# A change to a kernel

A Trainium2 kernel in Tile for eight cores. Each change is traced through the code before it is run; then its result is given, and at the end why.

## The inputs

From the reference program:

~~~python
kernel_name = 'mk_conv_preact_d2_conv_nhwc192_68cd6d'
~~~

The reference program's inputs, by name, type and shape, before any split over the cores:

~~~text
x: bfloat16 [8, 96, 96, 192]
L0_conv_W_in: bfloat16 [192, 384]
L0_conv_b_in: bfloat16 [384]
L0_conv_conv_w: bfloat16 [384, 1, 3, 3]
L0_conv_ln_g: bfloat16 [384]
L0_conv_ln_b: bfloat16 [384]
L0_conv_W_out: bfloat16 [384, 192]
L0_conv_b_out: bfloat16 [192]
L1_conv_dw_kernel: bfloat16 [7, 7, 1, 192]
L1_conv_dw_bias: bfloat16 [192]
L1_conv_ln_gamma: bfloat16 [192]
L1_conv_ln_beta: bfloat16 [192]
L1_conv_w0: bfloat16 [192, 768]
L1_conv_b0: bfloat16 [768]
L1_conv_w1: bfloat16 [768, 192]
L1_conv_b1: bfloat16 [192]
L1_conv_gamma: bfloat16 [192]
~~~

## The kernel

This version passes the check below. Parts that the changes do not touch are left out, as marked.

~~~python
import math
from concourse import mybir, masks
from concourse.libnrt import ArmIdentity
from concourse.kernels.custom_comms.operand import get_peer_info
AL = mybir.AluOpType
AF = mybir.ActivationFunctionType
BF = mybir.dt.bfloat16
F32 = mybir.dt.float32
I32 = mybir.dt.int32
AX = mybir.AxisListType
H = 96
C = 192
C2 = 384
NB = 12
NB7 = 24
DEC = 0.6
NT = 5
ORDERED = {mybir.EngineType.PE, mybir.EngineType.Activation, mybir.EngineType.DVE, mybir.EngineType.Pool}
RB = 14
TPH = [5, 5, 5, 5, 4]
def input_shard_spec():
    return {"x": (("core_a", "core_b", "hbm"), None, None, None)}
def compute(tc, nc, ins, emit):
# ... lines 24 to 29 left out
    ):
        xh = bp.tile([96, 96, C], BF, name="xh", offset=0)
        xw = bp.tile([96, 96, C], BF, name="xw", offset=37248)
        z = [bp.tile([97, 98, 98], BF, name=f"z{i}", offset=74496 + 19232 * i) for i in range(2)]
        for a, b in ((0, 20), (20, 45), (45, 70), (70, 96)):
            sp.dma_start(out=xh[:, a:b], in_=x[:, a:b, :])
        Win = bp.tile([96, 2, C2], BF, name="Win", offset=131648)
        sp.dma_start(out=Win[:], in_=ins["L0_conv_W_in"][:, :].rearrange("(h p) d -> p h d", h=2))
        bin_ = bp.tile([97, C2], BF, name="bin_", offset=133184)
        sp.dma_start(out=bin_[96:97, :], in_=ins["L0_conv_b_in"][:].unsqueeze(0))
        kraw = bp.tile([128, NB, 9], BF, name="kraw", offset=136224)
        for g in range(4):
            sp.dma_start(out=kraw[32 * g:32 * g + 32], in_=ins["L0_conv_conv_w"][:, 0, :, :].rearrange("(b c) u v -> c b (u v)", c=32))
        brow = bp.tile([96, C], BF, name="brow", offset=136448)
# ... lines 44 to 51 left out
        ident = cp.tile([128, 128], BF, name="ident")
        masks.make_identity(nc, ident[:])
        identf = cp.tile([128, 128], F32, name="identf")
        dve.tensor_copy(identf[:], ident[:])
        di = bp.tile([96, 98], I32, name="di", offset=129984)
        df = bp.tile([96, 98], F32, name="df", offset=130400)
        ee = bp.tile([96, 98], F32, name="ee", offset=130816)
        eq = bp.tile([96, 98], F32, name="eq", offset=131232)
        MW = cp.tile([96, 98], BF, name="MW")
        MH = cp.tile([96, 99], BF, name="MH")
# ... lines 62 to 70 left out
        ri = cp.tile([128, 48], I32, name="ri")
        rf = cp.tile([128, 48], F32, name="rf")
        Et = cp.tile([128, 48], F32, name="Et")
        Eb = cp.tile([128, 48], F32, name="Eb")
# ... lines 75 to 79 left out
        mask32 = cp.tile([128, 32], F32, name="mask32")
        dve.tensor_reduce(mask32[:], ident[:].rearrange("p (g c) -> p c g", c=32), AX.X, AL.add)
        mask8 = cp.tile([128, 8], F32, name="mask8")
        dve.tensor_reduce(mask8[:], ident[:].rearrange("p (g c) -> p c g", c=8), AX.X, AL.add)
        A8 = cp.tile([128, 16, 8], F32, name="A8")
        dve.tensor_copy(A8[:], mask8[:].unsqueeze(1).broadcast_to((128, 16, 8)))
        A8b = cp.tile([8, 128], BF, name="A8b")
        dve.tensor_copy(A8b[:].rearrange("p (s c) -> p s c", c=8), A8[0:8])
        bo4 = cp.tile([128, 32], BF, name="bo4")
# ... lines 89 to 91 left out
        G6 = cp.tile([96, 16, 6], F32, name="G6")
        pool.memset(G6[:], 1.0)
        pool.affine_select(out=G6[:], in_=G6[:], compare_op=AL.is_ge, fill=0.0, base=0, pattern=[[-6, 16], [0, 6]], channel_multiplier=1)
        pool.affine_select(out=G6[:], in_=G6[:], compare_op=AL.is_ge, fill=0.0, base=5, pattern=[[6, 16], [0, 6]], channel_multiplier=-1)
        ones = cp.tile([128, 128], BF, name="ones")
        dve.memset(ones[:], 1.0)
        mhalf = cp.tile([128, 16], F32, name="mhalf")
        pool.memset(mhalf[:], -0.5)
        def rsqrt_eps(out, var, eps, n):
            pool.tensor_scalar(var, var, 0.0, eps, AL.max, AL.add)
            pool.tensor_tensor(out, var, mhalf[:out.shape[0], :n], AL.pow)
        kp3 = cp.tile([128, NB, 4, 4], BF, name="kp3")
        dve.memset(kp3[:], 0.0)
        for pi in range(2):
            for pj in range(2):
                g = 2 * pi + pj
                dve.tensor_copy(kp3[32 * g:32 * g + 32, :, 1 - pi:4 - pi, 1 - pj:4 - pj],
                                kraw[32 * g:32 * g + 32].rearrange("p b (u v) -> p b u v", u=3))
        Wc = cp.tile([128, NB, C], BF, name="Wc")
        gl = cp.tile([128, NB], BF, name="gl")
# ... lines 112 to 114 left out
        Wo = bp.tile([128, 3, C], BF, name="Wo", offset=127680)
        sp.dma_start(out=Wo[:], in_=ins["L0_conv_W_out"][:, :].rearrange("(b c) d -> c b d", c=128))
        lnb = cp.tile([128, 3], BF, name="lnb")
        sp.dma_start(out=lnb[:], in_=ins["L0_conv_ln_b"][:].rearrange("(b c) -> c b", c=128))
        rows = cp.tile([1, 4, C], BF, name="rows")
# ... lines 120 to 122 left out
        k49 = bp.tile([49, C], BF, name="k49", offset=129600)
        sp.dma_start(out=k49[:], in_=ins["L1_conv_dw_kernel"][:, :, :, :].rearrange("a b o c -> (a b o) c"))
        dwb8 = cp.tile([8, NB7], BF, name="dwb8")
        sp.dma_start(out=dwb8[:], in_=ins["L1_conv_dw_bias"][:].rearrange("(c b) -> c b", c=8))
        w0 = cp.tile([96, 2, 768], BF, name="w0")
        sp.dma_start(out=w0[:], in_=ins["L1_conv_w0"][:, :].rearrange("(h p) d -> p h d", h=2))
        lg1 = cp.tile([96, 2], BF, name="lg1")
        sp.dma_start(out=lg1[:], in_=ins["L1_conv_ln_gamma"][:].rearrange("(h p) -> p h", h=2))
        lb1 = cp.tile([96, 2], BF, name="lb1")
        sp.dma_start(out=lb1[:], in_=ins["L1_conv_ln_beta"][:].rearrange("(h p) -> p h", h=2))
        b0 = cp.tile([128, 6], BF, name="b0")
        sp.dma_start(out=b0[:], in_=ins["L1_conv_b0"][:].rearrange("(m p) -> p m", p=128))
        w1 = cp.tile([128, 6, C], BF, name="w1")
        sp.dma_start(out=w1[:], in_=ins["L1_conv_w1"][:, :].rearrange("(m p) d -> p m d", p=128))
        W1 = bp.tile([128, NB, 2, 2, 2, 2, 32], BF, name="W1", offset=148416)
# ... lines 138 to 146 left out
        Wp = bp.tile([97, 2, C2], BF, name="Wp", offset=146496)
        bo_full = cp.tile([128, C], BF, name="bo_full")
        b1_full = cp.tile([128, C], BF, name="b1_full")
        dwb = cp.tile([128, NB7], F32, name="dwb")
        b0p = cp.tile([128, 6], F32, name="b0p")
        D4 = bp.tile([128, NB7, 180], BF, name="D4", offset=136896)
        kpad = bp.tile([96, 2, 225], BF, name="kpad", offset=145536)
        xTb = bp.tile([97, 2, 4, 98], BF, name="xTb", offset=133952)
        q4 = cp.tile([128, NB, 4, 48], BF, name="q4")
        Pb = bp.tile([128, NB, 4, 49], BF, name="Pb", offset=112960)
        KPS = NB7 * 225 + 64
        kscr = nc.dram_tensor("kscr", [8 * KPS], BF)
        dsc = cp.tile([128, 4], F32, name="dsc")
# ... lines 160 to 168 left out
        ):
            def ps():
                return pp.tile([128, 512], F32, name="b")
            g_ = gp.tile([96, 2, 96], F32, name="g")
            ssum = bp.tile([96, 2, 96], F32, name="ssum", offset=137632)
            ind = bp.tile([96, 98], BF, name="ind", offset=136896)
            zrow = bp.tile([98, 98], BF, name="zrow", offset=137216)
# ... lines 176 to 182 left out
            for w0_ in range(0, 96, 5):
                n = min(5, 96 - w0_)
                for hf in range(2):
                    zt = zp.tile([98, 5, 99], F32, name="zt")
# ... lines 187 to 198 left out
            def wpass(h0):
                n = min(5, 96 - h0)
                for hf in range(2):
                    zt = zp.tile([98, 5, 99], F32, name="zt")
# ... lines 203 to 214 left out
            corrE = [bp.tile([128, 48, 48], BF, name=f"corrE{i}", offset=118464 + 4608 * i) for i in range(2)]
            for i in range(2):
                pool.memset(corrE[i][:], 0.0)
            st1 = cp.tile([96, 2, 2], F32, name="st1")
            junk = bp.tile([97, 97], F32, name="junk", offset=135520)
# ... lines 220 to 225 left out
            mu1 = cp.tile([96, 2], F32, name="mu1")
            v1 = cp.tile([96, 2], F32, name="v1")
            r1 = cp.tile([96, 2], F32, name="r1")
            tb1 = cp.tile([96, 2], BF, name="tb1")
# ... lines 230 to 293 left out
        mixed = [bp.tile([128, NB, 2, TPH[t], 48], BF, name=f"mixed{t}", offset=moff[t]) for t in range(NT)]
        W4off = [[118464 + 6144 * b for b in range(3)], [0, 6144, 12288], [18432, 24576, 30720]]
        W4 = [[bp.tile([128, NB7, 128], BF, name=f"W4_{a}{b}", offset=W4off[a][b]) for b in range(3)] for a in range(3)]
        def build_W4(eng, a, k0=0, k1=24):
            for k in range(k0, k1):
                b, c = k // 8, k % 8
                o = W4[a][b][:].rearrange("p k (i j c) -> p k i j c", i=4, j=4)[:, :, :, :, c]
                i_ = D4[:].rearrange("p k (x y) -> p k x y", x=12)[:, :, 4 * a:4 * a + 4, 4 * b:4 * b + 4]
                if eng is act:
                    act.activation(o, i_, AF.Copy, scale=mask8[:, c:c + 1])
                else:
                    eng.tensor_scalar(o, i_, mask8[:, c:c + 1], None, AL.mult)
        with (
            tc.psum_pool(name="bps", bufs=5) as pp,
            tc.psum_pool(name="acc", bufs=1) as ap_,
        ):
            S1 = ap_.tile([128, 480], F32, name="S1")
            S2 = ap_.tile([128, 480], F32, name="S2")
            SZ = ap_.tile([64, 480], F32, name="SZ")
            def ps():
                return pp.tile([128, 512], F32, name="b")
            def prep0():
                pool.memset(kpad[:], 0.0)
                for hf in range(2):
                    t_ = ps()
# ... lines 319 to 322 left out
                zt64 = cp.tile([8, 64], BF, name="zt64")
# ... lines 324 to 330 left out
            def prep1():
                t_ = ps()
                lnbb = bp.tile([128, 3, 128], BF, name="lnbb", offset=128832)
# ... lines 334 to 341 left out
                gfull = cp.tile([128, C], BF, name="gfull")
# ... lines 343 to 347 left out
                t_ = ps()
                pe.matmul(t_[:, :NB7], A8b[:], dwb8[:], start=True, stop=True)
                dve.tensor_copy(dwb[:], t_[:, :NB7])
                t_ = ps()
                for m in range(6):
                    for hf in range(2):
                        pe.matmul(t_[:, m:m + 1], w0[:, hf, 128 * m:128 * m + 128], lb1[:, hf:hf + 1], start=hf == 0, stop=hf == 1)
                dve.tensor_tensor(b0p[:], t_[:, :6], b0[:], AL.add)
                lg1f = cp.tile([96, 2], F32, name="lg1f")
                dve.tensor_copy(lg1f[:], lg1[:])
                for hf in range(2):
                    dve.tensor_scalar(w0[:, hf], w0[:, hf], lg1f[:, hf:hf + 1], None, AL.mult)
            def prep2():
                for k in range(0, NB, 3):
                    dve.tensor_tensor(Wc[:, k:k + 3], Wc[:, k:k + 3], gl[:, k:k + 3].unsqueeze(2).broadcast_to((128, 3, C)), AL.mult)
            def prep3():
                t_ = ps()
                for kb in range(NB):
                    pe.matmul(t_[:, :C], ones[:], Wc[:, kb], start=kb == 0, stop=kb == NB - 1)
                cm = cp.tile([128, C], F32, name="cm")
                dve.tensor_single_scalar(cm[:], t_[:, :C], 1.0 / (4 * C2), AL.mult)
                for k in range(0, NB, 3):
                    dve.tensor_tensor(Wc[:, k:k + 3], Wc[:, k:k + 3], cm[:].unsqueeze(1).broadcast_to((128, 3, C)), AL.subtract)
            corrs = [bp.tile([128, 48, 48], BF, name=f"corr{i}", offset=64960 + 4608 * i) for i in range(2)]
            def corr_of(kb):
                return (corrE if kb < 2 else corrs)[kb % 2]
            def load_xp(t):
                nph = TPH[t]
                M = nph * 24
                if t in (2, 3):
                    xp = bp.tile([120, 16, C], BF, name="xp", offset=145536, bufs=2)
                else:
                    xp = sm.tile([120, 16, C], BF, name="ost", bufs=2)
                for ph in range(nph):
                    h0 = 4 * (5 * t + ph)
                    sp.dma_start(
                        out=xp[24 * ph:24 * ph + 24].rearrange("p (d e) c -> p d (e c)", d=4),
                        in_=x[h0:h0 + 4].rearrange("d (w e) c -> w d (e c)", e=4),
                    )
                (dve if t < 3 else pool).tensor_tensor(xp[:M], xp[:M], bo_full[:M].unsqueeze(1).broadcast_to((M, 16, C)), AL.add)
                xps[t] = xp
            xps = {}
            def do_corr(kb):
                co = corr_of(kb)
                R = RB
                bc = lambda ap, n, ax: ap
                def outer(o, e, e0, n1, q, q0, n2):
                    pool.tensor_tensor(o, e[:, e0:e0 + n1].unsqueeze(2).broadcast_to((128, n1, n2)),
                                       q[:, q0:q0 + n2].unsqueeze(1).broadcast_to((128, n1, n2)), AL.mult)
                def outer2(o, q, q0, n1, e, e0, n2):
                    pool.tensor_tensor(o, q[:, q0:q0 + n1].unsqueeze(2).broadcast_to((128, n1, n2)),
                                       e[:, e0:e0 + n2].unsqueeze(1).broadcast_to((128, n1, n2)), AL.mult)
# ... lines 400 to 404 left out
                tmp = sm.tile([128, 4, RB, RB], BF, name="ctmp")
# ... lines 406 to 408 left out
            def do_proj(kb):
                Pq = bp.tile([128, 49, 49], BF, name="Pq", offset=55296, bufs=2)
# ... lines 411 to 422 left out
            def do_conv(kb, Pq):
                co = corr_of(kb)
                sqs = []
                for t in range(NT):
                    nph = TPH[t]
                    t_ = ps()
                    N = nph * 48
# ... lines 430 to 438 left out
                    sq = sm.tile([128, 480], BF, name="sq", bufs=6)
# ... lines 440 to 442 left out
            def do_stats(kb, sqs):
                def one(S, qd, src):
                    pe.matmul(S[32 * qd:32 * qd + 32, :src.shape[1]], bo4[:], src, start=kb == 0, stop=kb == NB - 1,
                              tile_position=(0, 32 * qd), skip_group_check=True)
                mf = [mixed[t][:, kb].rearrange("p i r s -> p (i r s)") for t in range(NT)]
                for t in range(4):
                    one(S1, t, mf[t])
                one(SZ, 0, mf[4])
                for t in range(4):
                    one(S2, t, sqs[t][:])
                one(SZ, 1, sqs[4][:, :384])
# ... lines 454 to 473 left out
            m_ = bp.tile([128, 480], F32, name="lnm", offset=76416)
            v_ = bp.tile([128, 480], F32, name="lnv", offset=78336)
            act.activation(m_[:], S1[:], AF.Square, scale=1.0 / C2)
            dve.scalar_tensor_tensor(v_[:], S2[:], 1.0 / C2, m_[:], AL.mult, AL.subtract)
            m4 = bp.tile([32, 384], F32, name="lnm4", offset=81792)
            v4 = bp.tile([32, 384], F32, name="lnv4", offset=83328)
            act.activation(m4[:], SZ[0:32, :384], AF.Square, scale=1.0 / C2)
            dve.scalar_tensor_tensor(v4[:], SZ[32:64, :384], 1.0 / C2, m4[:], AL.mult, AL.subtract)
        x1 = bp.tile([120, NT, NB7, 16, 8], BF, name="x1", offset=55296)
        xhp = bp.tile([128, NB7, 26, 26], BF, name="xhp", offset=86016)
        rT = cp.tile([120, NT, 4, 4], F32, name="rT")
        gst = cp.tile([128, 2, 4, NT], F32, name="gst")
        def to_patches(t, j, t_, last):
            nph = TPH[t]
            M = nph * 24
            tv = t_[:].bitcast(BF)[:, :720].rearrange("p (k m) -> p k m", k=6)
            for k in range(6):
                pe.transpose(tv[:, k, :M], x1[:M, t, 6 * j + k].rearrange("p s c -> p (s c)"), ident[:M, :M])
            xv = xhp[:, 6 * j:6 * j + 6, 1 + 5 * t:1 + 5 * t + nph, 1:25]
            tr = tv[:, :, :M].rearrange("p k (r s) -> p k r s", s=24)
            if last:
                dve.tensor_scalar(xv, tr, 1.0, 0.0, AL.mult, AL.add, accum_out=gst[:, 0, j, t:t + 1])
            else:
                act.activation(xv, tr, AF.Copy, accum_out=gst[:, 0, j, t:t + 1])
            jk = sm.tile([128, 6, 120], BF, name="jk", bufs=2)
            act.activation(jk[:, :, :M], tv[:, :, :M], AF.Square, accum_out=gst[:, 1, j, t:t + 1])
        with (
            tc.psum_pool(name="cps", bufs=6) as pp,
            tc.psum_pool(name="ctp", bufs=2) as tp,
            tc.manual_schedule(engines=ORDERED),
        ):
            def ps():
                return pp.tile([128, 512], F32, name="b")
            def pt2():
                return tp.tile([128, 512], F32, name="tp")
            def wout(t, i, j, banks):
                M = TPH[t] * 24
                for kb in range(NB):
                    for g in range(4):
                        mf = mixed[t][32 * g:32 * g + 32, kb, i].rearrange("p r s -> p (r s)")
                        pe.matmul(banks[g][:M, j * 256:j * 256 + C], mf[:, j:j + 2 * M - 1:2],
                                  Wc[32 * g:32 * g + 32, kb, :], start=kb == 0, stop=kb == NB - 1,
                                  tile_position=(32 * g, 0))
            tbk = [ps(), ps(), pt2(), pt2()]
            for t in range(NT):
                src, base = (v_, 32 * (t % 4)) if t < 4 else (v4, 0)
                nph = TPH[t]
                M = nph * 24
                t_ = tbk[t % 4]
                for i in range(2):
                    for j in range(2):
                        o = 16 * (t // 4) + (i * 2 + j) * 4
                        s0 = i * nph * 48 + j
                        pe.matmul(t_[:M, o:o + 4], src[base:base + 4, s0:s0 + 2 * M - 1:2],
                                  identf[base:base + 4, base:base + 4], start=True, stop=True)
            for t in range(NT):
                M = TPH[t] * 24
                o = 16 * (t // 4)
                dve.tensor_scalar(rT[:M, t].rearrange("p a g -> p (a g)"), tbk[t % 4][:M, o:o + 16], 0.0, 1e-5, AL.max, AL.add)
            for a, b, M in ((0, 4, 120), (4, 5, 96)):
                act.activation(rT[:M, a:b], rT[:M, a:b], AF.Sqrt)
                dve.reciprocal(rT[:M, a:b], rT[:M, a:b])
            for t in range(NT):
                M = TPH[t] * 24
                xp = xps[t]
                for i in range(2):
                    banks = [ps() for g in range(4)]
                    for j in range(2):
                        wout(t, i, j, banks)
                        if t:
                            to_patches(t - 1, 2 * i + j, pt2(), False)
                    for j in range(2):
                        for g in range(4):
                            po, pj = 1 - g // 2, 1 - g % 2
                            pos = (2 * i + po) * 4 + 2 * j + pj
                            dve.scalar_tensor_tensor(
                                x1[:M, t, :, pos, :].rearrange("p b c -> p c b"),
                                banks[g][:M, j * 256:j * 256 + C].rearrange("p (c b) -> p c b", c=8),
                                rT[:M, t, i * 2 + j, g:g + 1],
                                xp[:M, pos, :].rearrange("p (c b) -> p c b", c=8), AL.mult, AL.add)
                    if t == 0 and i == 0:
                        dve.memset(xhp[:, :, 0, :], 0.0)
                        dve.memset(xhp[:, :, 25, :], 0.0)
                        dve.memset(xhp[:, :, 1:25, 0:26:25], 0.0)
                if t + 2 < NT:
                    load_xp(t + 2)
                for a, b in (((1, 0),), ((1, 1), (1, 2)), ((2, 0), (2, 1)), ((2, 2),), ())[t]:
                    build_W4(pool, a, 8 * b + 6, 8 * b + 8)
                    build_W4(dve, a, 8 * b, 8 * b + 4)
                    build_W4(act, a, 8 * b + 4, 8 * b + 6)
        with (
            tc.psum_pool(name="dconv", bufs=2) as pc,
            tc.psum_pool(name="dtb", bufs=1) as pt,
            tc.psum_pool(name="dmisc", bufs=3) as pm,
            tc.manual_schedule(engines=ORDERED),
        ):
            yc = bp.tile([128, NB7, 120], BF, name="yc", offset=49152)
            yb = bp.tile([120, 16, C], BF, name="yb", offset=148416)
            def conv(t, b0_, b1_):
                nph = TPH[t]
                M = nph * 24
                for b4 in range(b0_, b1_):
                    cps = pc.tile([128, 512], F32, name="cps")
                    cv = cps[:, :480].rearrange("p (k m) -> p k m", k=4)
                    for k in range(4):
                        blk = 4 * b4 + k
                        for a in range(3):
                            for b in range(3):
                                pe.matmul(cv[:, k, :M], W4[a][b][:, blk, :],
                                          xhp[:, blk, 5 * t + a:5 * t + a + nph, b:b + 24],
                                          start=a + b == 0, stop=a + b == 4)
                    dve.tensor_tensor(yc[:, 4 * b4:4 * b4 + 4, :M], cv[:, :, :M],
                                      dwb[:, 4 * b4:4 * b4 + 4].unsqueeze(2).broadcast_to((128, 4, M)), AL.add)
            todo = []
            rate = [4]
            warm = cp.tile([1, 1], F32, name="warm")
            flipped = [0]
            scaled = [0]
            def pump(n):
                for _ in range(n):
                    if not todo or flipped[0] < todo[0][0]:
                        return
                    todo.pop(0)[1]()
            def back(t):
                M = TPH[t] * 24
                tb = pt.tile([128, NB7, 16, 8], BF, name="tb")
                for blk in range(NB7):
                    pe.transpose(tb[:M, blk].rearrange("p s c -> p (s c)"), yc[:, blk, :M], ident[:])
                bs = sm.tile([120, 16, 6], F32, name="bs")
                mean = sm.tile([120, 16], F32, name="mean")
                var = sm.tile([120, 16], F32, name="var")
                rs = sm.tile([120, 16], F32, name="rs")
                nm = sm.tile([120, 16], F32, name="nm")
                split = t in (0, NT - 1)
                def stat(q):
                    dve.bn_stats(bs[:M, q, :], tb[:M, :, q, :])
                def finish():
                    dve.tensor_tensor(mean[:M], bs[:M, :, 1], bs[:M, :, 4], AL.subtract)
                    dve.tensor_tensor(var[:M], mean[:M], mean[:M], AL.mult)
                    dve.tensor_tensor(mean[:M], bs[:M, :, 1], bs[:M, :, 4], AL.add)
                    dve.scalar_tensor_tensor(var[:M], var[:M], 48.0, bs[:M, :, 2], AL.mult, AL.add)
                    dve.tensor_single_scalar(mean[:M], mean[:M], 0.5, AL.mult)
                    dve.tensor_tensor(var[:M], var[:M], bs[:M, :, 5], AL.add)
                    dve.tensor_single_scalar(var[:M], var[:M], 1.0 / C, AL.mult)
                    if t == 0:
                        dve.tensor_scalar(var[:M], var[:M], 0.0, 1e-6, AL.max, AL.add)
                        act.activation(rs[:M], var[:M], AF.Sqrt)
                        dve.reciprocal(rs[:M], rs[:M])
                        act.activation(warm[:], ident[:1, :1], AF.Gelu)
                    else:
                        rsqrt_eps(rs[:M], var[:M], 1e-6, 16)
                    pool.tensor_tensor(x1[:M, t], x1[:M, t],
                                       b1_full[:M].rearrange("p (b c) -> p b c", c=8).unsqueeze(2).broadcast_to((M, NB7, 16, 8)), AL.add)
                def shift():
                    dve.scalar_tensor_tensor(nm[:M], mean[:M], -1.0, rs[:M], AL.mult, AL.mult)
                def scale(q):
                    o = yb[:M, 15 - q, :].rearrange("p (c b) -> p c b", c=8)
                    i_ = tb[:M, :, q, :].rearrange("p b c -> p c b")
                    if split and q % 2:
                        act.activation(o, i_, AF.Identity, bias=nm[:M, q:q + 1], scale=rs[:M, q:q + 1])
                    else:
                        dve.tensor_scalar(o, i_, mean[:M, q:q + 1], rs[:M, q:q + 1], AL.subtract, AL.mult)
                    scaled[0] += 1
                todo.extend([(0, lambda q=q: stat(q)) for q in range(16)])
                todo.append((0, finish))
                if split:
                    todo.append((0, shift))
                todo.extend([(4 * t + (15 - q) // 4 - 3, lambda q=q: scale(q)) for q in range(15, -1, -1)])
            def flip(t, p4):
                M = TPH[t] * 24
                while scaled[0] < 16 * t + 4 * p4 + 4:
                    pump(1)
                flipped[0] += 1
                yT = bp.tile([96, 2, 4, 120], BF, name="yT", offset=41472, bufs=4)
                t_ = pm.tile([128, 512], F32, name="m")
                tv = t_[:].bitcast(BF)[:, :960].rearrange("p (h s m) -> p h s m", h=2, s=4)
                for hf in range(2):
                    for s in range(4):
                        pe.transpose(tv[:96, hf, s, :M], yb[:M, 4 * p4 + s, 96 * hf:96 * hf + 96], ident[:M, :M])
                act.activation(yT[:, :, :, :M], tv[:96, :, :, :M], AF.Copy)
                return yT
            def mlp1(t, p4, yT):
                M = TPH[t] * 24
                hT = bp.tile([128, 6, 4, 120], BF, name="hT", offset=136896, bufs=2)
                for m in range(6):
                    t_ = pm.tile([128, 512], F32, name="m")
                    tv = t_[:, :480].rearrange("p (s m) -> p s m", s=4)
                    for hf in range(2):
                        pe.matmul(tv[:, :, :M], w0[:, hf, 128 * m:128 * m + 128], yT[:, hf, :, :M],
                                  start=hf == 0, stop=hf == 1)
                    act.activation(hT[:, m, :, :M], tv[:, :, :M], AF.Gelu, bias=b0p[:, m:m + 1])
                return hT
            def mlp2(t, p4, ost, hT):
                M = TPH[t] * 24
                for s2 in range(2):
                    t_ = pm.tile([128, 512], F32, name="m")
                    tv = t_[:, :384].rearrange("p (s c) -> p s c", s=2)
                    for s in range(2):
                        for m in range(6):
                            pe.matmul(tv[:M, s, :], hT[:, m, 2 * s2 + s, :M], w1[:, m, :], start=m == 0, stop=m == 5)
                    p0 = 4 * p4 + 2 * s2
                    dve.tensor_tensor(ost[:M, p0:p0 + 2, :].rearrange("p s (c b) -> p s c b", c=8),
                                      tv[:M].rearrange("p s (c b) -> p s c b", c=8),
                                      x1[:M, t, :, p0:p0 + 2, :].rearrange("p b s c -> p s c b"), AL.add)
                    pump(rate[0])
            S4 = cp.tile([128, 4, 2], F32, name="S4")
            mu2 = cp.tile([128, 4], F32, name="mu2")
            v2 = cp.tile([128, 4], F32, name="v2")
            r2 = cp.tile([128, 4], F32, name="r2")
            t2 = cp.tile([128, 4], F32, name="t2")
            def pm_():
                return pm.tile([128, 512], F32, name="m")
            for j in range(4):
                t_ = pm_() if j < 3 else pc.tile([128, 512], F32, name="cps")
                to_patches(NT - 1, j, t_, True)
            dve.tensor_reduce(S4[:].rearrange("p j s -> p s j"), gst[:], AX.X, AL.add)
            t_ = pm_()
            pe.matmul(t_[:, :8], A8[:].rearrange("p a b -> p (a b)"), S4[:].rearrange("p j s -> p (j s)"), start=True, stop=True)
            gv = t_[:, :8].rearrange("p (j s) -> p s j", s=2)
            dve.tensor_single_scalar(mu2[:], gv[:, 0], inv, AL.mult)
            dve.tensor_tensor(v2[:], mu2[:], mu2[:], AL.mult)
            dve.scalar_tensor_tensor(v2[:], gv[:, 1], inv, v2[:], AL.mult, AL.subtract)
            dve.tensor_scalar(v2[:], v2[:], 0.0, 1e-5, AL.max, AL.add)
            act.activation(r2[:], v2[:], AF.Sqrt)
            dve.reciprocal(r2[:], r2[:])
            dve.scalar_tensor_tensor(t2[:], mu2[:], -1.0, r2[:], AL.mult, AL.mult)
            for j in range(4):
                v = xhp[:, 6 * j:6 * j + 6, 1:8, 1:25]
                dve.tensor_scalar(v, v, r2[:, j:j + 1], t2[:, j:j + 1], AL.mult, AL.add)
                if j > 1:
                    conv(0, j - 2, j - 1)
            for j in range(4):
                v = xhp[:, 6 * j:6 * j + 6, 8:25, 1:25]
                act.activation(v, v, AF.Identity, scale=r2[:, j:j + 1], bias=t2[:, j:j + 1])
            conv(0, 2, 6)
            back(0)
            pump(8)
            for b4 in range(6):
                conv(1, b4, b4 + 1)
                pump(8)
                if b4 == 4:
                    yts = [flip(0, 0), flip(0, 1)]
            hT = mlp1(0, 0, yts.pop(0))
            for n in range(4 * NT):
                t, p4 = n // 4, n % 4
                nph = TPH[t]
                M = nph * 24
                last = t == NT - 1
                rate[0] = 3 if t + 2 < NT else 5
                if p4 == 0:
                    ost = sm.tile([120, 16, C], BF, name="ost", bufs=2)
                    if not last:
                        back(t + 1)
                        pump(8)
                nx = mlp1((n + 1) // 4, (n + 1) % 4, yts.pop(0)) if n + 1 < 4 * NT else None
                mlp2(t, p4, ost, hT)
                hT = nx
                if p4 < 3 and t + 2 < NT:
                    for b4 in (2 * p4, 2 * p4 + 1):
                        conv(t + 2, b4, b4 + 1)
                        pump(rate[0])
                if n + 2 < 4 * NT:
                    yts.append(flip((n + 2) // 4, (n + 2) % 4))
                if last:
                    emit(t, ost, nph, M, p4, p4 + 1)
                elif p4 % 2:
                    emit(t, ost, nph, M, p4 - 1, p4 + 1)
def kernel(tc, ins, outs):
    nc = tc.nc
    out = outs[0]
    pieces = [(t, d, d + 2) for t in range(NT - 1) for d in (0, 2)] + [(NT - 1, d, d + 1) for d in range(4)]
    stages = {(t, a): nc.dram_tensor(f"stage{t}{a}", [8, TPH[t], b - a, 96, 192], BF) for t, a, b in pieces}
    pid = nc.sync.partition_id()
    is0 = nc.sync.snap(pid == 0)
    n_arm = 128
    at = {ArmIdentity(k, n=n_arm).logical: ArmIdentity(k, n=n_arm).pa for k in range(n_arm)}
    with tc.collective(replica_groups=[list(range(8))], shared_outs=[v[:] for v in stages.values()], sems=len(pieces)) as cc:
        left = list(cc.sems)
        def emit(t, ost, nph, M, d0, d1):
            h0, h1 = 20 * t, 20 * t + 4 * nph
            part = stages[t, d0]
            recv = left.pop(0)
            for arm in tc.SwitchCoreId([mybir.EngineType.Pool], n=n_arm):
                r = arm.logical % 8
                dst = at[arm.logical - r]
                cc.remote_dma(
                    part[r].rearrange("ph d (w e) c -> ph w d (e c)", e=4),
                    ost[:M, 4 * d0:4 * d1].rearrange("p a c -> p (a c)"),
                    remote_sem=recv, pid=dst.pnc, routing_id=dst.rid,
                    dma_engine_mask=get_peer_info(arm.pa, dst).peer_dma_mask,
                )
                if r == 0:
                    tot = 0
                    for q in range(8):
                        src = at[arm.logical + q]
                        tot += bin(get_peer_info(src, arm.pa).peer_dma_mask).count("1")
                    cc.wait_inc(recv, tot, acquire=[part[:]])
            for ph in range(nph):
                a, b = h0 + 4 * ph + d0, h0 + 4 * ph + d1
                nc.sync.dma_start(
                    out=out[:, a:b].rearrange("r d w c -> r (d w c)").rearrange("r (a f) -> a r f", a=16),
                    in_=part[:, ph].rearrange("r d w c -> r (d w c)").rearrange("r (a f) -> a r f", a=16), cond=is0)
        compute(tc, nc, ins, emit)
~~~

## The check

Each version is built for the chip and then run in the instruction-level simulator with its race detector on. The run must end, and the outputs must be finite and agree with the reference within bounds. A version can fail by a data race, a semaphore race, a deadlock, NaN or inf, wrong values, a read of memory that it has not written, or a refusal by the build. The simulator fills memory that was never written with NaN and refuses most reads of bytes that still belong to an earlier tile. Tile gives a tile its slot at its first write; tiles of one tag take their slots in the order in which the code first writes them, while other ready work may be reordered; a deadlock over slots is found when the kernel is built.

## Change 1, to the kernel above

~~~diff
--- before.py
+++ after.py
@@ -100,6 +100,14 @@
         def rsqrt_eps(out, var, eps, n):
             pool.tensor_scalar(var, var, 0.0, eps, AL.max, AL.add)
             pool.tensor_tensor(out, var, mhalf[:out.shape[0], :n], AL.pow)
+        def newton(y, v, tmp):
+            yi = y.bitcast(I32)
+            dve.tensor_single_scalar(yi, v.bitcast(I32), 1, AL.logical_shift_right)
+            dve.tensor_scalar(yi, yi, -1, 0x5F3759DF, AL.mult, AL.add)
+            for _ in range(2):
+                dve.tensor_tensor(tmp, y, y, AL.mult)
+                dve.scalar_tensor_tensor(tmp, tmp, -0.5, v, AL.mult, AL.mult)
+                dve.scalar_tensor_tensor(y, tmp, 1.5, y, AL.add, AL.mult)
         kp3 = cp.tile([128, NB, 4, 4], BF, name="kp3")
         dve.memset(kp3[:], 0.0)
         for pi in range(2):
@@ -303,10 +311,9 @@
                     act.activation(o, i_, AF.Copy, scale=mask8[:, c:c + 1])
                 else:
                     eng.tensor_scalar(o, i_, mask8[:, c:c + 1], None, AL.mult)
-        with (
-            tc.psum_pool(name="bps", bufs=5) as pp,
-            tc.psum_pool(name="acc", bufs=1) as ap_,
-        ):
+        bc_pool = tc.psum_pool(name="bps", bufs=5)
+        pp = bc_pool.__enter__()
+        with tc.psum_pool(name="acc", bufs=1) as ap_:
             S1 = ap_.tile([128, 480], F32, name="S1")
             S2 = ap_.tile([128, 480], F32, name="S2")
             SZ = ap_.tile([64, 480], F32, name="SZ")
@@ -354,7 +361,7 @@
                         pe.matmul(t_[:, m:m + 1], w0[:, hf, 128 * m:128 * m + 128], lb1[:, hf:hf + 1], start=hf == 0, stop=hf == 1)
                 dve.tensor_tensor(b0p[:], t_[:, :6], b0[:], AL.add)
                 lg1f = cp.tile([96, 2], F32, name="lg1f")
-                dve.tensor_copy(lg1f[:], lg1[:])
+                dve.tensor_single_scalar(lg1f[:], lg1[:], math.sqrt(C), AL.mult)
                 for hf in range(2):
                     dve.tensor_scalar(w0[:, hf], w0[:, hf], lg1f[:, hf:hf + 1], None, AL.mult)
             def prep2():
@@ -482,85 +489,134 @@
         x1 = bp.tile([120, NT, NB7, 16, 8], BF, name="x1", offset=55296)
         xhp = bp.tile([128, NB7, 26, 26], BF, name="xhp", offset=86016)
         rT = cp.tile([120, NT, 4, 4], F32, name="rT")
-        gst = cp.tile([128, 2, 4, NT], F32, name="gst")
-        def to_patches(t, j, t_, last):
+        gst = cp.tile([128, 4, NT], F32, name="gst")
+        S4 = cp.tile([128, 4, 2], F32, name="S4")
+        mu2 = cp.tile([128, 4], F32, name="mu2")
+        v2 = cp.tile([128, 4], F32, name="v2")
+        r2 = cp.tile([128, 4], F32, name="r2")
+        t2 = cp.tile([128, 4], F32, name="t2")
+        n2 = cp.tile([128, 4], F32, name="n2")
+        def to_patches(t, j, t_, on_dve, gram):
             nph = TPH[t]
             M = nph * 24
             tv = t_[:].bitcast(BF)[:, :720].rearrange("p (k m) -> p k m", k=6)
             for k in range(6):
-                pe.transpose(tv[:, k, :M], x1[:M, t, 6 * j + k].rearrange("p s c -> p (s c)"), ident[:M, :M])
+                xb = x1[:M, t, 6 * j + k].rearrange("p s c -> p (s c)")
+                pe.transpose(tv[:, k, :M], xb, ident[:M, :M])
+                pe.matmul(gram[:, j, :], xb, xb, start=t + j + k == 0, stop=t == NT - 1 and j == 3 and k == 5, skip_group_check=True)
             xv = xhp[:, 6 * j:6 * j + 6, 1 + 5 * t:1 + 5 * t + nph, 1:25]
             tr = tv[:, :, :M].rearrange("p k (r s) -> p k r s", s=24)
-            if last:
-                dve.tensor_scalar(xv, tr, 1.0, 0.0, AL.mult, AL.add, accum_out=gst[:, 0, j, t:t + 1])
+            if on_dve:
+                dve.tensor_scalar(xv, tr, 1.0, 0.0, AL.mult, AL.add, accum_out=gst[:, j, t:t + 1])
             else:
-                act.activation(xv, tr, AF.Copy, accum_out=gst[:, 0, j, t:t + 1])
-            jk = sm.tile([128, 6, 120], BF, name="jk", bufs=2)
-            act.activation(jk[:, :, :M], tv[:, :, :M], AF.Square, accum_out=gst[:, 1, j, t:t + 1])
+                act.activation(xv, tr, AF.Copy, accum_out=gst[:, j, t:t + 1])
         with (
-            tc.psum_pool(name="cps", bufs=6) as pp,
-            tc.psum_pool(name="ctp", bufs=2) as tp,
+            tc.psum_pool(name="cps2", bufs=1) as p2,
+            tc.psum_pool(name="ctp", bufs=1) as tp,
+            tc.psum_pool(name="gramp", bufs=1) as gpool,
             tc.manual_schedule(engines=ORDERED),
         ):
+            cyc = [0]
             def ps():
-                return pp.tile([128, 512], F32, name="b")
+                k = cyc[0] % 6
+                cyc[0] += 1
+                return pp.tile([128, 512], F32, name="b") if k < 5 else p2.tile([128, 512], F32, name="b2")
             def pt2():
                 return tp.tile([128, 512], F32, name="tp")
-            def wout(t, i, j, banks):
+            def wout(t, i, j, banks, o=0):
                 M = TPH[t] * 24
                 for kb in range(NB):
                     for g in range(4):
                         mf = mixed[t][32 * g:32 * g + 32, kb, i].rearrange("p r s -> p (r s)")
-                        pe.matmul(banks[g][:M, j * 256:j * 256 + C], mf[:, j:j + 2 * M - 1:2],
+                        pe.matmul(banks[g][:M, o:o + C], mf[:, j:j + 2 * M - 1:2],
                                   Wc[32 * g:32 * g + 32, kb, :], start=kb == 0, stop=kb == NB - 1,
                                   tile_position=(32 * g, 0))
-            tbk = [ps(), ps(), pt2(), pt2()]
-            for t in range(NT):
+            def resid(t, i, j, banks, o=0):
+                M = TPH[t] * 24
+                for g in range(4):
+                    po, pj = 1 - g // 2, 1 - g % 2
+                    pos = (2 * i + po) * 4 + 2 * j + pj
+                    dve.scalar_tensor_tensor(
+                        x1[:M, t, :, pos, :].rearrange("p b c -> p c b"),
+                        banks[g][:M, o:o + C].rearrange("p (c b) -> p c b", c=8),
+                        rT[:M, t, i * 2 + j, g:g + 1],
+                        xps[t][:M, pos, :].rearrange("p (c b) -> p c b", c=8), AL.mult, AL.add)
+            banks0 = [ps() for g in range(4)]
+            for j in range(2):
+                wout(0, 0, j, banks0, 256 * j)
+            gram_ = gpool.tile([128, 512], F32, name="gram")
+            gram = gram_[:].rearrange("p (j m) -> p j m", j=4)
+            tbk = [ps(), ps(), gram_, pt2()]
+            def rt_t(t):
                 src, base = (v_, 32 * (t % 4)) if t < 4 else (v4, 0)
                 nph = TPH[t]
                 M = nph * 24
-                t_ = tbk[t % 4]
                 for i in range(2):
                     for j in range(2):
                         o = 16 * (t // 4) + (i * 2 + j) * 4
                         s0 = i * nph * 48 + j
-                        pe.matmul(t_[:M, o:o + 4], src[base:base + 4, s0:s0 + 2 * M - 1:2],
+                        pe.matmul(tbk[t % 4][:M, o:o + 4], src[base:base + 4, s0:s0 + 2 * M - 1:2],
                                   identf[base:base + 4, base:base + 4], start=True, stop=True)
-            for t in range(NT):
+            def rt_e(t):
                 M = TPH[t] * 24
                 o = 16 * (t // 4)
                 dve.tensor_scalar(rT[:M, t].rearrange("p a g -> p (a g)"), tbk[t % 4][:M, o:o + 16], 0.0, 1e-5, AL.max, AL.add)
-            for a, b, M in ((0, 4, 120), (4, 5, 96)):
+            def rt_s(a, b, M):
                 act.activation(rT[:M, a:b], rT[:M, a:b], AF.Sqrt)
                 dve.reciprocal(rT[:M, a:b], rT[:M, a:b])
+            pool.memset(xhp[:, :, 0, :], 0.0)
+            pool.memset(xhp[:, :, 25, :], 0.0)
+            pool.memset(xhp[:, :, 1:25, 0:26:25], 0.0)
+            rt_t(0)
+            rt_e(0)
+            rt_s(0, 1, 120)
+            for t in range(1, NT):
+                rt_t(t)
+            warm = cp.tile([1, 1], F32, name="warm")
+            jobs = []
             for t in range(NT):
-                M = TPH[t] * 24
-                xp = xps[t]
                 for i in range(2):
-                    banks = [ps() for g in range(4)]
                     for j in range(2):
-                        wout(t, i, j, banks)
-                        if t:
-                            to_patches(t - 1, 2 * i + j, pt2(), False)
-                    for j in range(2):
-                        for g in range(4):
-                            po, pj = 1 - g // 2, 1 - g % 2
-                            pos = (2 * i + po) * 4 + 2 * j + pj
-                            dve.scalar_tensor_tensor(
-                                x1[:M, t, :, pos, :].rearrange("p b c -> p c b"),
-                                banks[g][:M, j * 256:j * 256 + C].rearrange("p (c b) -> p c b", c=8),
-                                rT[:M, t, i * 2 + j, g:g + 1],
-                                xp[:M, pos, :].rearrange("p (c b) -> p c b", c=8), AL.mult, AL.add)
-                    if t == 0 and i == 0:
-                        dve.memset(xhp[:, :, 0, :], 0.0)
-                        dve.memset(xhp[:, :, 25, :], 0.0)
-                        dve.memset(xhp[:, :, 1:25, 0:26:25], 0.0)
+                        if t + i == 0:
+                            banks, o = banks0, 256 * j
+                        else:
+                            banks, o = [ps() for g in range(4)], 0
+                            wout(t, i, j, banks)
+                            if t:
+                                to_patches(t - 1, 2 * i + j, pt2(), False, gram)
+                        resid(t, i, j, banks, o)
+                        if t + i + j == 0:
+                            for u in range(1, NT):
+                                rt_e(u)
+                        if t + i == 0 and j == 1:
+                            rt_s(1, 4, 120)
+                            rt_s(4, 5, 96)
+                            act.activation(warm[:], rT[:1, 4, 0, 0:1], AF.Gelu)
+                        for q in range((0, 2, 4, 4, 2)[t]):
+                            a, k = jobs.pop(0)
+                            eng = (act, dve)[q % 2] if t in (1, 4) else ((act, dve, act, pool), (act, dve, act, dve))[j][q]
+                            build_W4(eng, a, k, k + 1)
                 if t + 2 < NT:
                     load_xp(t + 2)
                 for a, b in (((1, 0),), ((1, 1), (1, 2)), ((2, 0), (2, 1)), ((2, 2),), ())[t]:
-                    build_W4(pool, a, 8 * b + 6, 8 * b + 8)
-                    build_W4(dve, a, 8 * b, 8 * b + 4)
-                    build_W4(act, a, 8 * b + 4, 8 * b + 6)
+                    jobs += [(a, 8 * b + c) for c in range(8)]
+            assert not jobs
+            for j in range(4):
+                to_patches(NT - 1, j, ps() if j else pt2(), j % 2, gram)
+            junk2 = sm.tile([128, 128], BF, name="jk", bufs=2)
+            for j in range(4):
+                dve.scalar_tensor_tensor(junk2[:], gram[:, j, :], 1.0, identf[:], AL.mult, AL.mult, accum_out=S4[:, j, 1:2])
+            dve.tensor_reduce(S4[:, :, 0], gst[:], AX.X, AL.add)
+            gk = pt2()
+            pe.matmul(gk[:, :8], A8[:].rearrange("p a b -> p (a b)"), S4[:].rearrange("p j s -> p (j s)"), start=True, stop=True)
+            gv = gk[:, :8].rearrange("p (j s) -> p s j", s=2)
+            dve.tensor_single_scalar(mu2[:], gv[:, 0], inv, AL.mult)
+            dve.scalar_tensor_tensor(n2[:], mu2[:], -1.0, mu2[:], AL.mult, AL.mult)
+            dve.scalar_tensor_tensor(v2[:], gv[:, 1], inv, n2[:], AL.mult, AL.add)
+            dve.tensor_scalar(v2[:], v2[:], 0.0, 1e-5, AL.max, AL.add)
+            newton(r2[:], v2[:], n2[:])
+            dve.scalar_tensor_tensor(t2[:], mu2[:], -1.0, r2[:], AL.mult, AL.mult)
+        bc_pool.__exit__(None, None, None)
         with (
             tc.psum_pool(name="dconv", bufs=2) as pc,
             tc.psum_pool(name="dtb", bufs=1) as pt,
@@ -586,7 +642,6 @@
                                       dwb[:, 4 * b4:4 * b4 + 4].unsqueeze(2).broadcast_to((128, 4, M)), AL.add)
             todo = []
             rate = [4]
-            warm = cp.tile([1, 1], F32, name="warm")
             flipped = [0]
             scaled = [0]
             def pump(n):
@@ -604,40 +659,25 @@
                 var = sm.tile([120, 16], F32, name="var")
                 rs = sm.tile([120, 16], F32, name="rs")
                 nm = sm.tile([120, 16], F32, name="nm")
-                split = t in (0, NT - 1)
                 def stat(q):
                     dve.bn_stats(bs[:M, q, :], tb[:M, :, q, :])
                 def finish():
-                    dve.tensor_tensor(mean[:M], bs[:M, :, 1], bs[:M, :, 4], AL.subtract)
-                    dve.tensor_tensor(var[:M], mean[:M], mean[:M], AL.mult)
+                    dve.tensor_tensor(nm[:M], bs[:M, :, 1], bs[:M, :, 4], AL.subtract)
+                    dve.tensor_tensor(var[:M], bs[:M, :, 2], bs[:M, :, 5], AL.add)
+                    dve.scalar_tensor_tensor(nm[:M], nm[:M], 48.0, nm[:M], AL.mult, AL.mult)
                     dve.tensor_tensor(mean[:M], bs[:M, :, 1], bs[:M, :, 4], AL.add)
-                    dve.scalar_tensor_tensor(var[:M], var[:M], 48.0, bs[:M, :, 2], AL.mult, AL.add)
+                    dve.scalar_tensor_tensor(var[:M], nm[:M], C * 1e-6, var[:M], AL.add, AL.add)
                     dve.tensor_single_scalar(mean[:M], mean[:M], 0.5, AL.mult)
-                    dve.tensor_tensor(var[:M], var[:M], bs[:M, :, 5], AL.add)
-                    dve.tensor_single_scalar(var[:M], var[:M], 1.0 / C, AL.mult)
-                    if t == 0:
-                        dve.tensor_scalar(var[:M], var[:M], 0.0, 1e-6, AL.max, AL.add)
-                        act.activation(rs[:M], var[:M], AF.Sqrt)
-                        dve.reciprocal(rs[:M], rs[:M])
-                        act.activation(warm[:], ident[:1, :1], AF.Gelu)
-                    else:
-                        rsqrt_eps(rs[:M], var[:M], 1e-6, 16)
+                    newton(rs[:M], var[:M], nm[:M])
                     pool.tensor_tensor(x1[:M, t], x1[:M, t],
                                        b1_full[:M].rearrange("p (b c) -> p b c", c=8).unsqueeze(2).broadcast_to((M, NB7, 16, 8)), AL.add)
-                def shift():
-                    dve.scalar_tensor_tensor(nm[:M], mean[:M], -1.0, rs[:M], AL.mult, AL.mult)
                 def scale(q):
                     o = yb[:M, 15 - q, :].rearrange("p (c b) -> p c b", c=8)
                     i_ = tb[:M, :, q, :].rearrange("p b c -> p c b")
-                    if split and q % 2:
-                        act.activation(o, i_, AF.Identity, bias=nm[:M, q:q + 1], scale=rs[:M, q:q + 1])
-                    else:
-                        dve.tensor_scalar(o, i_, mean[:M, q:q + 1], rs[:M, q:q + 1], AL.subtract, AL.mult)
+                    dve.tensor_scalar(o, i_, mean[:M, q:q + 1], rs[:M, q:q + 1], AL.subtract, AL.mult)
                     scaled[0] += 1
                 todo.extend([(0, lambda q=q: stat(q)) for q in range(16)])
                 todo.append((0, finish))
-                if split:
-                    todo.append((0, shift))
                 todo.extend([(4 * t + (15 - q) // 4 - 3, lambda q=q: scale(q)) for q in range(15, -1, -1)])
             def flip(t, p4):
                 M = TPH[t] * 24
@@ -676,64 +716,43 @@
                                       tv[:M].rearrange("p s (c b) -> p s c b", c=8),
                                       x1[:M, t, :, p0:p0 + 2, :].rearrange("p b s c -> p s c b"), AL.add)
                     pump(rate[0])
-            S4 = cp.tile([128, 4, 2], F32, name="S4")
-            mu2 = cp.tile([128, 4], F32, name="mu2")
-            v2 = cp.tile([128, 4], F32, name="v2")
-            r2 = cp.tile([128, 4], F32, name="r2")
-            t2 = cp.tile([128, 4], F32, name="t2")
-            def pm_():
-                return pm.tile([128, 512], F32, name="m")
-            for j in range(4):
-                t_ = pm_() if j < 3 else pc.tile([128, 512], F32, name="cps")
-                to_patches(NT - 1, j, t_, True)
-            dve.tensor_reduce(S4[:].rearrange("p j s -> p s j"), gst[:], AX.X, AL.add)
-            t_ = pm_()
-            pe.matmul(t_[:, :8], A8[:].rearrange("p a b -> p (a b)"), S4[:].rearrange("p j s -> p (j s)"), start=True, stop=True)
-            gv = t_[:, :8].rearrange("p (j s) -> p s j", s=2)
-            dve.tensor_single_scalar(mu2[:], gv[:, 0], inv, AL.mult)
-            dve.tensor_tensor(v2[:], mu2[:], mu2[:], AL.mult)
-            dve.scalar_tensor_tensor(v2[:], gv[:, 1], inv, v2[:], AL.mult, AL.subtract)
-            dve.tensor_scalar(v2[:], v2[:], 0.0, 1e-5, AL.max, AL.add)
-            act.activation(r2[:], v2[:], AF.Sqrt)
-            dve.reciprocal(r2[:], r2[:])
-            dve.scalar_tensor_tensor(t2[:], mu2[:], -1.0, r2[:], AL.mult, AL.mult)
             for j in range(4):
                 v = xhp[:, 6 * j:6 * j + 6, 1:8, 1:25]
                 dve.tensor_scalar(v, v, r2[:, j:j + 1], t2[:, j:j + 1], AL.mult, AL.add)
-                if j > 1:
-                    conv(0, j - 2, j - 1)
-            for j in range(4):
                 v = xhp[:, 6 * j:6 * j + 6, 8:25, 1:25]
                 act.activation(v, v, AF.Identity, scale=r2[:, j:j + 1], bias=t2[:, j:j + 1])
-            conv(0, 2, 6)
+                if j:
+                    conv(0, j - 1, j)
+            conv(0, 3, 6)
             back(0)
-            pump(8)
             for b4 in range(6):
+                pump((5, 6, 6, 4, 4, 4)[b4])
                 conv(1, b4, b4 + 1)
-                pump(8)
-                if b4 == 4:
-                    yts = [flip(0, 0), flip(0, 1)]
+            yts = [flip(0, 0), flip(0, 1)]
             hT = mlp1(0, 0, yts.pop(0))
+            pump(16)
+            back(1)
             for n in range(4 * NT):
                 t, p4 = n // 4, n % 4
                 nph = TPH[t]
                 M = nph * 24
                 last = t == NT - 1
-                rate[0] = 3 if t + 2 < NT else 5
+                rate[0] = 3 if t + 2 < NT else 6
                 if p4 == 0:
                     ost = sm.tile([120, 16, C], BF, name="ost", bufs=2)
-                    if not last:
-                        back(t + 1)
-                        pump(8)
                 nx = mlp1((n + 1) // 4, (n + 1) % 4, yts.pop(0)) if n + 1 < 4 * NT else None
+                if n + 2 < 4 * NT:
+                    yts.append(flip((n + 2) // 4, (n + 2) % 4))
                 mlp2(t, p4, ost, hT)
                 hT = nx
                 if p4 < 3 and t + 2 < NT:
                     for b4 in (2 * p4, 2 * p4 + 1):
                         conv(t + 2, b4, b4 + 1)
                         pump(rate[0])
-                if n + 2 < 4 * NT:
-                    yts.append(flip((n + 2) // 4, (n + 2) % 4))
+                if p4 == 3 and t + 2 < NT:
+                    while scaled[0] < 16 * (t + 2):
+                        pump(1)
+                    back(t + 2)
                 if last:
                     emit(t, ost, nph, M, p4, p4 + 1)
                 elif p4 % 2:
~~~

### Trace

1. Hunks in order.
 - `newton` is added: DVE ops on int32 views and fp32.
 - `bps` is entered by hand as `bc_pool` and outlives `acc`.
 - `lg1f` is multiplied by `math.sqrt(C)`.
 - `gst` shrinks to [128,4,NT]; `S4`, `mu2`, `v2`, `r2`, `t2` move up and `n2` is new. `to_patches` gains Gram matmuls and loses the Square pass.
 - The output-projection block uses `bps` (5 banks) plus `cps2`, `ctp`, `gramp` (1 each); rT work is split, residuals go per j, W4 building becomes a job list, and the statistics move in here.
 - `back` uses `newton`; `shift` and the ACT half of the scaling go.
 - The last stage reorders conv, flip, back and pump.

2. Banks. While `acc` is open: 5 + S1, S2, SZ = 8. After it closes: 5+1+1+1 = 8. `bc_pool.__exit__` precedes the last stage: `dconv` 2, `tb` 24·128·2 = 6144 B = 3, `dmisc` 3, again 8. Enter and exit nest properly, so space closes.

3. Can slots of `b` deadlock? `banks0` takes calls 0-3 (`b`), `tbk[0]` call 4 (`b`), `tbk[1]` call 5 (`b2`). Job (0,1,0) takes calls 6-9 and needs `banks0` back, whose last reader is `resid(0,0,1)`. That DVE work needs `rt_t`, `rt_e(0)` and `rt_s(0,1,120)`, all earlier on PE, DVE and ACT. Job (0,1,1) takes calls 10-13, needing `b2` (last read by `rt_e(1)`, in the `u` loop before) and three `b` slots, which `resid(0,0,1)` and `resid(0,1,0)`, both earlier on DVE, leave free. A middle trip, (1,0,0), takes calls 14-17 after earlier residuals. After 72 further calls the count is 78, and the last three `to_patches` take `b` slots. No cycle appears.

4. x1 occupies 55296 to 86016 and covers `lnv` (78336 to 80256) and `lnm4`/`lnv4` (81792 to 84864). Could `resid(0,0,0)`, its first write, wait on a later reader of `v_` or `v4`? All of `rt_t(0)` to `rt_t(4)` are written before the job loop, so PE reaches them first. `rt_t(4)` reuses `tbk[0]` at columns 16-31; at worst it waits for `rt_e(0)`, which precedes the residual on DVE. The suspicion closes on `for t in range(1, NT): rt_t(t)`. xhp starts at 86016, so its Pool memsets do not wait on `v_`.

5. Gram bank. `rt_t(2)` leaves 16 columns and set bits; `rt_e(2)` reads them before Gram use. Only the matmul with `t + j + k == 0` has start. The Trainium skill's PSUM page says a first matmul clears the bits over its whole 2 KiB bank on the written quadrants; the output has 128 partitions, so all four quadrants clear. Then j=1,2,3 first overwrite and later add, on disjoint 128-column ranges. No second start clears a partial sum, and the transposes go to another bank. The last matmul is t=4, j=3, k=5 with stop. With M=96 only the contraction shrinks.

6. Is the diagonal the old second moment? `gram[p,j,p]` sums x1[m, 6j+k, p]² over k, m and t, which is what Square summed. Multiplying by `identf` and accumulating into `S4[:, j, 1:2]` gives that diagonal when the accumulator adds, the intended use. One PSUM operand is taken, the other is SBUF, and the accumulator is F32. `gst[:, j, t]` is written for all 20 pairs, ACT or DVE. `S4[:, :, 0]` gets the reduce, so all of S4 is written before the fp32 matmul into `gk`.

7. `newton`. The shift is on raw int32 bits. The multiply-add runs through fp32: values near 5e8 and 1e9 round by up to about 64, roughly 1e-5 of a mantissa, inside what the Newton steps remove. Each step gives y(1.5 − 0.5vy²); two leave about 5e-6 relative error. `v2` is clamped and gets 1e-5; in `back` v is squares plus C·1e-6. Neither is zero, so no NaN arises.

8. Scaling. `finish` forms 48d² + M2a + M2b + C·1e-6 = C(var+1e-6), so rs is short by √C. `lg1f` supplies √C into w0. `b0p` reads w0 before that scaling line, so the bias is right. `nm` is written by `finish` before `newton` uses it as scratch.

9. Jobs. Appends: 8, 16, 16, 8 after t=0..3. Pops: 0, 2·4, 4·4, 4·4, 2·4. `assert not jobs` holds. W4[1][0] at 0 to 6144 is written in t=1, after mixed0's last matmul; building starts later than the t whose end appends it, so the `mixed` tiles are freer than before. W4[2][2] is complete during t=4, before conv.

10. Normalising and conv. conv(0,0) follows j=0,1; conv(0,1) reads blocks 4-7, covered by j≤1; conv(0,2) reads blocks 8-11, covered by j=1; conv(0,3..5) follows all. Both row parts are emitted before any reader.

11. Can the build loop for ever in `flip` or the new `while`? Each `back` queues 33 items. For t=0, pumps 5+6+6+4+4+4 = 29 do 12 scales; flips need 4 and 8. `pump(16)` finishes the last 4, so `back(1)` may take the single `tb` slot. Flipped is 2. n=0: flip makes it 3, 12 pumps. n=1: flipped 4, 24 pumps. n=2: flip(1,0) needs 20 scaled and 16+7 = 23 are done; then 33 pumps. n=3: `scaled >= 32` already, `back(2)` follows. Thresholds 1..4 are met.

12. A middle trip, t=1: thresholds 5..8, flipped 6 at n=3 and 8 at n=5; n=6 needs 36, has 39. The last: `back(4)` at n=11, flipped 14, thresholds 13..16. n=12 and n=13 raise flipped to 16 and pump 24; flip(4,0) needs 68, has 71. n=14 finishes. At n=15, t+2=5 skips `back`. Every loop ends.

13. Last-stage buffers. `yc` is overwritten by conv(t+2) after `back(t+1)` transposed it. yb rows of the next t wait in `todo` for the flips that read them. hT has 2 slots: mlp1(n+1) needs mlp2(n-1) done, which is earlier. `yts` is appended one trip before it is popped. `finish(1)` falls in n=1, before mlp2(1,0) reads x1[1]. `emit` keeps its order, so collective semaphores are untouched.

14. `warm` reads `rT[:1, 4, 0, 0:1]` after `rt_s(4,5,96)`. Partly unseen are do_conv, do_corr, do_proj, prep0, prep1, compute and wpass. The riskiest new access is the shared Gram bank, closed by the single `start=t + j + k == 0`; next is x1's first write over `v_`, closed by the early `rt_t` loop. No fault was found, so the forecast is a pass, with residual doubt on the builder's acceptance of the accumulator form and integer views.

Verdict before the run: it passes the check (chance of passing: 82 in 100).

### Result

The version passed the check.

## Why change 1 passed

A near version deadlocked:

~~~text
concourse.bass_interp.DeadlockException: Deadlock detected!
Tile tb_5418 (needed by I-5419, InstMatmult from kernel.py::656) is waiting for a slot of tag 'tb' (without tag= or offset=, a tile's tag is its name) of pool 'dtb' (bufs=1); all of that tag's slots are held by tb_5095.
If the tiles on a line above must be live at the same time, raise bufs= for their tag or give some of them another tag.
Core 0, ins I-5420, InstMatmult from kernel.py::656 deadlocked waiting for instruction I-5419, InstMatmult from kernel.py::656 to start in instruction I-5420
[cut]
~~~

From that version to this one:

~~~diff
--- before.py
+++ after.py
@@ -730,6 +730,7 @@
                 conv(1, b4, b4 + 1)
             yts = [flip(0, 0), flip(0, 1)]
+            hT = mlp1(0, 0, yts.pop(0))
+            pump(16)
             back(1)
-            hT = mlp1(0, 0, yts.pop(0))
             for n in range(4 * NT):
                 t, p4 = n // 4, n % 4
~~~

The easiest place to break was `tb = pt.tile(...)` in `back`: `dtb` has `bufs=1`, so `back(1)` can write only after every reader of the first `tb` is done. `back(0)` queues 16 stats, `finish` and 16 scales, 33 items. The pumps `(5, 6, 6, 4, 4, 4)` run 29, leaving four scales that still read that tile. `flip(0, 0)` and `flip(0, 1)` need 4 and 8 scales, already done, so they pump nothing. `pump(16)` before `back(1)` emits the last four, whose thresholds are at most 0.

The near version had `back(1)` straight after the flips and no `pump(16)`. Its message says that `tb_5418`, needed by I-5419, waits for tag `tb`, held by `tb_5095`. Line 656 is the `pe.transpose` in `back`: the diff's hunk header puts the `var` line, three lines below it, at 659. By the counts above, `tb_5095` is the first strip's tile and I-5419 the first transpose of `back(1)`. The four scales would next be pumped inside `mlp2(0, 0)`, behind its DVE add, which needs matmuls queued behind those transposes on PE. `flip(0, 2)` needs 12 scales and pumps none before that, so the cycle stands. The rule, one slot held until its tile's last reader, comes from `bufs=1` and the message.

Later strips are protected by `while scaled[0] < 16 * (t + 2)` before `back(t + 2)`.

The trace in hindsight. The forecast was right. Step 11 decided it: its count of 29 pumps, 12 scales and four finished by `pump(16)` is exact, and it says that this lets `back(1)` take the single `tb` slot. Step 14 nevertheless ranked the Gram bank riskiest, where the near run shows the slot. Recounted: 78 bank calls, 48 jobs appended and popped, 23, 39 and 71 scales against needs of 20, 36 and 68. Step 9's claim about `mixed0` and offset 0 rests on the left-out `moff`. The pass settles the doubt about the accumulator form and the integer views for the build and simulator; chip behaviour is not run.

To carry over. When deferred work is drained by counted pumps and a tile has one slot, count the queued readers left at the next tile's first write, and check that none is emitted only behind work that needs that write.
